# A change to a kernel

A Trainium2 kernel in Tile for eight cores. Each change is traced through the code before it is run; then its result is given, and at the end why.

## The inputs

From the reference program:

~~~python
kernel_name = 'mk_prb_d1_jaxref_r4_faa65b'
~~~

The reference program's inputs, by name, type and shape, before any split over the cores:

~~~text
L0_attn_x: bfloat16 [16, 512, 256]
L0_attn_Wq: bfloat16 [512, 256]
L0_attn_Wkv_down: bfloat16 [64, 256]
L0_attn_Wk_up: bfloat16 [512, 64]
L0_attn_Wv_up: bfloat16 [512, 64]
L0_attn_Wo: bfloat16 [256, 512]
L0_ffn_w_gate: bfloat16 [704, 256]
L0_ffn_w_up: bfloat16 [704, 256]
L0_ffn_w_down: bfloat16 [256, 704]
~~~

## The kernel

This version passes the check below.

~~~python
import concourse.bass as bass
from concourse import mybir
from concourse.kernels.custom_comms.mesh import tile_mesh_allgather_device
from concourse.libnrt import PhysicalAddress, get_dma_mask_from_physical, logical_to_physical_core_id
F32 = mybir.dt.float32
F16 = mybir.dt.float16
BF = mybir.dt.bfloat16
I32 = mybir.dt.int32
U16 = mybir.dt.uint16
A = mybir.AluOpType
AF = mybir.ActivationFunctionType
X = mybir.AxisListType.X
ALL = ("core_a", "core_b", "hbm")
GROUPS = [list(range(8))]
NT = 8
NH = 16
P1 = 4
ET = mybir.EngineType
MANUAL = {ET.PE, ET.DVE, ET.Activation, ET.Pool, ET.SP}
MAGIC = 1.5 * 2.0**22
NORM_ON_ACT = range(0, NH, 2)
def input_shard_spec():
    return {
        "L0_attn_x": (ALL, None, None),
        "L0_ffn_w_gate": (("core_a", "core_b"), "hbm"),
        "L0_ffn_w_up": (("core_a", "core_b"), "hbm"),
        "L0_ffn_w_down": (ALL, None),
    }
def gather_on_rank0(tc, cc, recv, out, mine):
    for arm in tc.SwitchCoreId([mybir.EngineType.Pool]):
        me = arm.logical % 8
        phys = [logical_to_physical_core_id(arm.logical - me + r, arm.node_id_4, trn_type="TRN2") for r in range(8)]
        masks = [get_dma_mask_from_physical(p, phys[0]) for p in phys]
        to = PhysicalAddress.from_phys(phys[0])
        cc.remote_dma(out[:, me], mine, remote_sem=recv, pid=to.pnc, routing_id=to.rid, dma_engine_mask=masks[me])
        if me == 0:
            cc.wait_inc(recv, sum(m.bit_count() for m in masks), acquire=[out])
def v16(ap):
    return ap.rearrange("p (b j) -> p b j", j=16)
def ajb(ap):
    return ap.rearrange("p (a j b) -> p a j b", a=4, j=16)
def bc(ap):
    return ap.rearrange("p (a b) -> p a b", a=4)[:, :, None, :].to_broadcast([128, 4, 16, 11])
def fp4_exponent(nc, y, e):
    nc.vector.tensor_scalar(e.bitcast(I32), y.bitcast(I32), 0x7F800000, None, A.bitwise_and)
    nc.vector.tensor_scalar(e, e, 1.0, MAGIC, A.max, A.mult)
def fp4_grid(nc, y, e, y3, out, scale_bc):
    nc.gpsimd.tensor_tensor(y, y, e, A.add)
    nc.gpsimd.tensor_tensor(y, y, e, A.subtract)
    nc.gpsimd.tensor_tensor(out, y3, scale_bc, A.mult)
def kernel(tc, ins, outs):
    nc = tc.nc
    out = outs[0]
    x = ins["L0_attn_x"]
    with (
        tc.sbuf_pool(name="const", bufs=1) as cp,
        tc.sbuf_pool(name="work", bufs=2) as wp,
        tc.sbuf_pool(name="pexp", bufs=3) as ep,
        tc.psum_pool(name="psA", bufs=2) as pA,
        tc.psum_pool(name="psB", bufs=3) as pB,
        tc.psum_pool(name="psC", bufs=3) as pC,
        tc.manual_schedule(engines=MANUAL),
    ):
        due, clock = [], [0]
        def later(n, f, *a):
            due.append((clock[0] + n, f, a))
        def tick():
            now = [d for d in due if d[0] <= clock[0]]
            due[:] = [d for d in due if d[0] > clock[0]]
            for _, f, a in now:
                f(*a)
            clock[0] += 1
        xb = cp.tile([128, NT, 256], BF, name="xb")
        xf = x[:, :, :].rearrange("b (t p) d -> p (b t) d", p=128)
        nc.sync.dma_start(out=xb[:, 0:2, :], in_=xf[:, 0:2, :])
        nc.scalar.dma_start(out=xb[:, 2:4, :], in_=xf[:, 2:4, :])
        wkv = cp.tile([64, 256], BF, name="wkv")
        nc.scalar.dma_start(out=wkv[:], in_=ins["L0_attn_Wkv_down"][:, :])
        wk = cp.tile([128, 4, 64], BF, name="wk")
        nc.scalar.dma_start(out=wk[:], in_=ins["L0_attn_Wk_up"][:, :].rearrange("(k p) m -> p k m", p=128))
        wq = cp.tile([128, 4, 256], BF, name="wq")
        nc.scalar.dma_start(out=wq[:], in_=ins["L0_attn_Wq"][:, :].rearrange("(k p) m -> p k m", p=128))
        for i in range(2, 4):
            nc.sync.dma_start(out=xb[:, 2 * i : 2 * i + 2, :], in_=xf[:, 2 * i : 2 * i + 2, :])
        wgu = cp.tile([88, 4, 128], BF, name="wgu")
        nc.sync.dma_start(out=wgu[:, 0:2, :], in_=ins["L0_ffn_w_gate"][:, :].rearrange("(h p) c -> p h c", p=88))
        nc.sync.dma_start(out=wgu[:, 2:4, :], in_=ins["L0_ffn_w_up"][:, :].rearrange("(h p) c -> p h c", p=88))
        wd = cp.tile([32, 704], BF, name="wd")
        nc.sync.dma_start(out=wd[:], in_=ins["L0_ffn_w_down"][:, :])
        wv = cp.tile([128, 4, 64], BF, name="wv")
        nc.sync.dma_start(out=wv[:], in_=ins["L0_attn_Wv_up"][:, :].rearrange("(k p) m -> p k m", p=128))
        wo = cp.tile([128, 2, 512], BF, name="wo")
        nc.sync.dma_start(out=wo[:], in_=ins["L0_attn_Wo"][:, :].rearrange("(k p) m -> p k m", p=128))
        warm = cp.tile([128, 512], BF, name="warm")
        nc.vector.memset(warm[:], 0.0)
        mhalf = cp.tile([128, 4], F32, name="mhalf")
        nc.vector.memset(mhalf[:], -0.5)
        idf = cp.tile([128, 128], F32, name="idf")
        nc.gpsimd.memset(idf[:], 0.0)
        nc.gpsimd.affine_select(
            out=idf[:], in_=idf[:], compare_op=A.not_equal, fill=1.0, base=0,
            pattern=[[-1, 128]], channel_multiplier=1,
        )
        idh = cp.tile([128, 128], F16, name="idh")
        idb = cp.tile([128, 128], BF, name="idb")
        dummy = cp.tile([128, 4], F32, name="dummy")
        nc.scalar.activation(dummy[:], mhalf[:], AF.Exp)
        LT = [cp.tile([128, 1024], F16, name=f"LT{i}") for i in range(2)]
        QA = [cp.tile([128, 8, 512], F16, name=f"QA{i}") for i in range(2)]
        LR = [slice(0, 64), slice(64, 128)]
        ZR = [slice(64, 128), slice(0, 64)]
        OR = [slice(64, 65), slice(0, 1)]
        for i in range(2):
            eng = (nc.vector, nc.gpsimd)[i]
            eng.memset(LT[i][ZR[i], :], 0.0)
            eng.memset(LT[i][OR[i], :], -1.0)
            for g in (0, 4):
                eng.memset(QA[i][ZR[i], g : g + 4, :], 0.0)
        Ln = cp.tile([128, NT, 65], F16, name="Ln")
        nc.gpsimd.memset(Ln[:, :, 64:65], 1.0)
        def warm_up(n):
            for _ in range(n):
                pwm = pB.tile([128, 512], F32, name="pwm", tag="B")
                nc.tensor.matmul(pwm[:], warm[:, 0:128], warm[:], start=True, stop=True)
        st = cp.tile([128, NT, 6], F32, name="st")
        mv = cp.tile([128, NT, 2], F32, name="mv")
        rstd = cp.tile([128, NT], F32, name="rstd")
        nmean = cp.tile([128, NT], F32, name="nmean")
        xn = cp.tile([128, NT, 256], F16, name="xn")
        xn32 = cp.tile([128, NT, 256], F32, name="xn32")
        xnT = cp.tile([128, 2, 1024], F16, name="xnT")
        def ln_stats(t):
            nc.vector.bn_stats(st[:, t, :], xb[:, t, :])
            nc.vector.bn_aggr(mv[:, t, :], st[:, t, :])
        def ln_rstd(hb):
            sl = slice(4 * hb, 4 * hb + 4)
            nc.vector.tensor_scalar(rstd[:, sl], mv[:, sl, 1], 1e-5, None, A.add)
            nc.gpsimd.tensor_tensor(rstd[:, sl], rstd[:, sl], mhalf[:], A.pow)
        def ln_xn(t):
            nc.vector.tensor_scalar(xn[:, t, :], xb[:, t, :], mv[:, t, 0:1], rstd[:, t : t + 1], A.subtract, A.mult)
        def ln_nmean(hb):
            sl = slice(4 * hb, 4 * hb + 4)
            nc.vector.scalar_tensor_tensor(nmean[:, sl], mv[:, sl, 0], -1.0, rstd[:, sl], A.mult, A.mult)
        def xn_transpose(hb):
            ts = range(4 * hb, 4 * hb + 4)
            for k in range(2):
                pt = pC.tile([128, 4, 128], F16, name="pt", tag="C")
                for t in ts:
                    nc.tensor.transpose(pt[:, t - 4 * hb, :], xn[:, t, k * 128 : k * 128 + 128], idh[:])
                nc.scalar.copy(xnT[:, k, hb * 512 : hb * 512 + 512], pt[:].rearrange("p a b -> p (a b)"))
        wkvT = cp.tile([128, 2, 128], F16, name="wkvT")
        Mw = cp.tile([128, 2, 4, 128], F16, name="Mw")
        def weights_qk():
            pw = pC.tile([128, 2, 64], BF, name="pw", tag="C")
            for k in range(2):
                nc.tensor.transpose(pw[:, k, :], wkv[:, k * 128 : k * 128 + 128], idb[0:64, 0:64])
            nc.scalar.copy(wkvT[:, :, 0:64], pw[:])
            nc.scalar.copy(wkvT[:, :, 64:128], pw[:])
            for par in range(2):
                pm = pA.tile([128, 2, 4, 64], F32, name="pm", tag="A")
                for mt in range(2):
                    for pr in range(4):
                        nc.tensor.matmul(
                            pm[:, mt, pr, :],
                            wq[64 * par : 64 * par + 64, pr, mt * 128 : mt * 128 + 128],
                            wk[64 * par : 64 * par + 64, pr, :],
                            start=True, stop=True,
                        )
                nc.scalar.mul(Mw[:, :, :, 64 * par : 64 * par + 64], pm[:], 0.125)
        def latents(b):
            tk = slice(b * 512, b * 512 + 512)
            pl = pA.tile([128, 512], F32, name="pl", tag="A")
            for k in range(2):
                nc.tensor.matmul(pl[:], wkvT[:, k, :], xnT[:, k, tk], start=(k == 0), stop=(k == 1))
            nc.vector.tensor_copy(LT[0][0:64, tk], pl[0:64, :])
            nc.scalar.copy(LT[1][64:128, tk], pl[64:128, :])
        def latents_n(b):
            pn = pA.tile([128, 4, 64], F32, name="pn", tag="A")
            for t in range(4):
                for k in range(2):
                    nc.tensor.matmul(
                        pn[:, t, :], xnT[:, k, (4 * b + t) * 128 : (4 * b + t + 1) * 128], wkvT[:, k, 0:64],
                        start=(k == 0), stop=(k == 1),
                    )
            nc.scalar.copy(Ln[:, 4 * b : 4 * b + 4, 0:64], pn[:])
        def queries(g):
            b, pr = divmod(g, 4)
            pq = pC.tile([128, 512], F32, name="pq", tag="C")
            for k in range(2):
                nc.tensor.matmul(
                    pq[:], Mw[:, k, pr, :], xnT[:, k, b * 512 : b * 512 + 512], start=(k == 0), stop=(k == 1)
                )
            nc.scalar.copy(QA[0][0:64, g, :], pq[0:64, :])
            nc.scalar.copy(QA[1][64:128, g, :], pq[64:128, :])
        wguq = cp.tile([88, 4, 128], F16, name="wguq")
        wdq = cp.tile([32, 704], F16, name="wdq")
        wsend = cp.tile([128, 544], F16, name="wsend")
        wall = cp.tile([128, 8, 544], F16, name="wall")
        nc.gpsimd.memset(wsend[64:128, 512:544], 0.0)
        wspec = {
            "gu": (88, 32, wgu[:].rearrange("p a b -> p (a b)")),
            "d": (32, 44, wd[:]),
        }
        wst = {}
        for tag, (P, NB, _) in wspec.items():
            F = NB * 16
            wst[tag] = [
                cp.tile([P, n], F32, name=f"w{i}_{tag}") for i, n in enumerate((NB, NB, F, F))
            ]
        def wq_scale(tag):
            P, NB, w = wspec[tag]
            am = wst[tag][0]
            nc.vector.tensor_reduce(am[:], v16(w), X, A.max, apply_absolute_value=True)
        def wq_inv(tag):
            am, iv, _, _ = wst[tag]
            nc.vector.tensor_scalar(am[:], am[:], 1.0 / 6.0, 1e-12, A.mult, A.max)
            nc.vector.reciprocal(iv[:], am[:])
        def wq_ratio(tag):
            P, NB, w = wspec[tag]
            am, iv, y, _ = wst[tag]
            nc.vector.tensor_scalar(iv[:], iv[:], 1.0 - 2.0**-22, None, A.mult)
            nc.gpsimd.tensor_tensor(v16(y[:]), v16(w), iv[:, :, None].to_broadcast([P, NB, 16]), A.mult)
        def wq_grid(tag):
            am, _, y, e = wst[tag]
            fp4_exponent(nc, y[:], e[:])
            if tag == "gu":
                fp4_grid(
                    nc, y[:], e[:], v16(y[:]), v16(wguq[:].rearrange("p a b -> p (a b)")),
                    am[:, :, None].to_broadcast([88, 32, 16]),
                )
            else:
                fp4_grid(
                    nc, y[:], e[:], y[:].rearrange("p (a b j) -> p a b j", a=4, j=16),
                    wdq[:].rearrange("p (a j b) -> p a b j", a=4, j=16),
                    am[:].rearrange("p (a b) -> p a b", a=4)[:, :, :, None].to_broadcast([32, 4, 11, 16]),
                )
        def send_gu():
            pg = pC.tile([128, 4, 88], F16, name="pg", tag="C")
            for i in range(4):
                nc.tensor.transpose(pg[:, i, :], wguq[:, i, :], idh[0:88, 0:88])
            nc.vector.tensor_copy(
                wsend[:, 0:352].rearrange("p (m j b) -> p m j b", m=2, j=16),
                pg[:].rearrange("p a b -> p (a b)").rearrange("p (m b j) -> p m j b", m=2, j=16),
            )
        def send_d():
            pd = pC.tile([128, 6, 32], F16, name="pd", tag="C")
            for c in range(6):
                n = 128 if c < 5 else 64
                nc.tensor.transpose(pd[0:n, c, :], wdq[:, c * 128 : c * 128 + n], idh[0:32, 0:32])
            ds = wsend[:, 352:544].rearrange("p (c o) -> p c o", c=6)
            nc.vector.tensor_copy(ds[:, 0:5, :], pd[:, 0:5, :])
            nc.vector.tensor_copy(ds[0:64, 5, :], pd[0:64, 5, :])
            later(1, send_all)
        def send_all():
            tile_mesh_allgather_device(tc, wall[:], wsend[:], "R p f -> S p R f", replica_groups=GROUPS)
        wak = wall[:].rearrange("p (a k) n -> p a k n", k=2)
        def w_up(m, k, hf):
            return wak[:, 2 * hf : 2 * hf + 2, k, 176 * m : 176 * m + 176]
        def w_down(c):
            return wall[:, :, 352 + 32 * c : 384 + 32 * c]
        woT = cp.tile([128, 4, 256], BF, name="woT")
        BT = cp.tile([128, 4, 256], F16, name="BT")
        def weights_vo(step):
            if step == 0:
                pwo = pC.tile([128, 4, 256], BF, name="pwo", tag="C")
                for dt_ in range(4):
                    for ot in range(2):
                        nc.tensor.transpose(
                            pwo[:, dt_, ot * 128 : ot * 128 + 128], wo[:, ot, dt_ * 128 : dt_ * 128 + 128], idb[:]
                        )
                nc.scalar.copy(woT[:], pwo[:])
                return
            half = step - 1
            pb = pC.tile([128, 2, 256], F32, name="pb", tag="C")
            for par in range(2):
                ps = slice(64 * par, 64 * par + 64)
                for i in range(2):
                    pr = 2 * half + i
                    nc.tensor.matmul(pb[ps, i, :], wv[ps, pr, :], woT[ps, pr, :], start=True, stop=True)
            nc.scalar.copy(BT[:, 2 * half : 2 * half + 2, :], pb[:])
        xq = cp.tile([128, NT, 256], F16, name="xq")
        xqT = cp.tile([128, 2, 1024], F16, name="xqT")
        def normal_x(t2):
            for t in (t2, t2 + 1):
                nc.scalar.activation(
                    xn32[:, t, :], xb[:, t, :], AF.Identity, bias=nmean[:, t : t + 1], scale=rstd[:, t : t + 1]
                )
        fl = "p t (b j) -> p (t b) j"
        def quant_x(t2):
            d3 = xn32[:, t2 : t2 + 2, :].rearrange(fl, j=16)
            am = wp.tile([128, 32], F32, name="am_x")
            nc.vector.tensor_reduce(am[:], d3, X, A.max, apply_absolute_value=True)
            later(1, quant_x1, t2, d3, am)
        def quant_x1(t2, d3, am):
            nc.vector.tensor_scalar(am[:], am[:], 1.0 / 6.0, 1e-12, A.mult, A.max)
            later(1, quant_x2, t2, d3, am)
        def quant_x2(t2, d3, am):
            iv = wp.tile([128, 32], F32, name="iv_x")
            nc.vector.reciprocal(iv[:], am[:])
            y = wp.tile([128, 512], F32, name="y_x")
            nc.gpsimd.tensor_tensor(v16(y[:]), d3, iv[:, :, None].to_broadcast([128, 32, 16]), A.mult)
            later(3, quant_x3, t2, am, y)
        def quant_x3(t2, am, y):
            e = wp.tile([128, 512], F32, name="e_x")
            fp4_exponent(nc, y[:], e[:])
            fp4_grid(
                nc, y[:], e[:], v16(y[:]), xq[:, t2 : t2 + 2, :].rearrange(fl, j=16),
                am[:, :, None].to_broadcast([128, 32, 16]),
            )
            later(6, xq_transpose, t2)
        def xq_transpose(t2):
            px = pC.tile([128, 2, 2, 128], F16, name="px", tag="C")
            for i in range(2):
                for k in range(2):
                    nc.tensor.transpose(px[:, k, i, :], xq[:, t2 + i, k * 128 : k * 128 + 128], idh[:])
            nc.scalar.copy(xqT[:, :, t2 * 128 : t2 * 128 + 256], px[:].rearrange("p k t c -> p k (t c)"))
        On = cp.tile([128, NT, 512], F16, name="On")
        OT = cp.tile([128, 4, 1024], F16, name="OT")
        mcs, PTs, pos_ = {}, {}, {}
        def head(h):
            g, par = divmod(h, 2)
            return g, par, g // 4, g % 4
        def s_max(h, qt):
            g, par, b, pr = head(h)
            if par == 0 and qt == 0:
                mcs[g] = wp.tile([128, 2, 4], F16, name="mc", bufs=3)
            ps = pB.tile([128, 512], F32, name="ps", tag="B")
            nc.tensor.matmul(
                ps[:], QA[par][:, g, qt:512:4], LT[par][:, b * 512 : b * 512 + 512], start=True, stop=True
            )
            return g, par, qt, ps
        def s_max_reduce(g, par, qt, ps):
            nc.vector.tensor_reduce(mcs[g][:, par, qt : qt + 1], ps[:], X, A.max)
            if qt == 3:
                nc.sync.dma_start(out=QA[par][OR[par], g, :], in_=mcs[g][:, par, :])
        def scores(h, kt):
            g, par, b, pr = head(h)
            if kt == 0:
                PTs[h] = ep.tile([128, 4, 512], F16, name="PT")
            sT = pA.tile([128, 512], F32, name="sT", tag="A")
            ks = slice((4 * b + kt) * 128, (4 * b + kt) * 128 + 128)
            nc.tensor.matmul(sT[:], LT[par][:, ks], QA[par][:, g, :], start=True, stop=True)
            nc.scalar.activation(PTs[h][:, kt, :], sT[:], AF.Exp)
        def av(h, qt):
            g, par, b, pr = head(h)
            if qt == 0:
                pos_[h] = pC.tile([128, 4, 65], F32, name="po", tag="C")
            for kt in range(4):
                nc.tensor.matmul(
                    pos_[h][:, qt, :], PTs[h][:, kt, qt * 128 : qt * 128 + 128], Ln[:, 4 * b + kt, :],
                    start=(kt == 0), stop=(kt == 3),
                )
            if qt == 3:
                rl = wp.tile([128, 4], F32, name="rl")
                nc.vector.reciprocal(rl[:], pos_[h][:, :, 64])
                later(1, norm, h, rl)
        def norm(h, rl):
            g, par, b, pr = head(h)
            po = pos_[h]
            hh = 2 * pr + par
            if h in NORM_ON_ACT:
                for q in range(4):
                    nc.scalar.mul(On[:, 4 * b + q, hh * 64 : hh * 64 + 64], po[:, q, 0:64], rl[:, q : q + 1])
            else:
                nc.vector.tensor_tensor(
                    On[:, 4 * b : 4 * b + 4, hh * 64 : hh * 64 + 64], po[:, :, 0:64],
                    rl[:, :, None].to_broadcast([128, 4, 64]), A.mult,
                )
            if h % 2 == 1:
                later(2, o_transpose, h // 2)
        def o_transpose(g):
            b, pr = divmod(g, 4)
            pot = pC.tile([128, 4, 128], F16, name="pot", tag="C")
            for qt in range(4):
                nc.tensor.transpose(pot[:, qt, :], On[:, 4 * b + qt, pr * 128 : pr * 128 + 128], idh[:])
            nc.scalar.copy(OT[:, pr, b * 512 : b * 512 + 512], pot[:].rearrange("p a b -> p (a b)"))
        def scores2(s, i):
            qh, h = s // 8, 8 + s % 8
            g, par, b, pr = head(h)
            if i == 0:
                PTs[NH + s] = ep.tile([128, 4, 256], F16, name="PT2")
            pool, tag = (pA, "A") if s < 6 or i == 0 else (pB, "B")
            sT = pool.tile([128, 2, 256], F32, name="sT2", tag=tag)
            for k in range(2):
                ks = slice((4 + 2 * i + k) * 128, (4 + 2 * i + k) * 128 + 128)
                nc.tensor.matmul(
                    sT[:, k, :], LT[par][:, ks], QA[par][:, g, 256 * qh : 256 * qh + 256], start=True, stop=True
                )
            nc.scalar.activation(PTs[NH + s][:, 2 * i : 2 * i + 2, :], sT[:], AF.Exp)
        def av2(s, i):
            qh, hh_ = s // 8, s % 8
            if i == 0:
                pos_[NH + s] = pC.tile([128, 2, 65], F32, name="po2", tag="C")
            po = pos_[NH + s]
            for kt in range(4):
                nc.tensor.matmul(
                    po[:, i, :], PTs[NH + s][:, kt, i * 128 : i * 128 + 128], Ln[:, 4 + kt, :],
                    start=(kt == 0), stop=(kt == 3),
                )
            if i == 1:
                rl = wp.tile([128, 2], F32, name="rl2")
                nc.vector.reciprocal(rl[:], po[:, :, 64])
                later(1, norm2, s, rl)
        def norm2(s, rl):
            qh, hh_ = s // 8, s % 8
            po = pos_[NH + s]
            t0 = 4 + 2 * qh
            if s % 2 == 0:
                for q in range(2):
                    nc.scalar.mul(On[:, t0 + q, hh_ * 64 : hh_ * 64 + 64], po[:, q, 0:64], rl[:, q : q + 1])
            else:
                nc.vector.tensor_tensor(
                    On[:, t0 : t0 + 2, hh_ * 64 : hh_ * 64 + 64], po[:, :, 0:64],
                    rl[:, :, None].to_broadcast([128, 2, 64]), A.mult,
                )
                later(2, o_transpose2, s % 8 // 2, qh)
        def o_transpose2(pr, qh):
            t0 = 4 + 2 * qh
            pot = pC.tile([128, 2, 128], F16, name="pot2", tag="C")
            for q in range(2):
                nc.tensor.transpose(pot[:, q, :], On[:, t0 + q, pr * 128 : pr * 128 + 128], idh[:])
            nc.scalar.copy(OT[:, pr, t0 * 128 : t0 * 128 + 256], pot[:].rearrange("p a b -> p (a b)"))
        hh = cp.tile([128, NT, 704], F16, name="hh")
        mine = cp.tile([128, NT, 256], BF, name="mine")
        acc = cp.tile([128, 2, 256], F32, name="acc")
        hqT_s = {}
        hq_s = [cp.tile([128, 768], BF, name=f"hq{i}") for i in range(3)]
        for i in range(3):
            nc.gpsimd.memset(hq_s[i][:, 704:768], 0.0)
        def ffn_up(t, hf):
            pgu = []
            for m, pool, tag in ((0, pA, "A"), (1, pC, "C")):
                p2 = pool.tile([128, 2, 176], F32, name="p2" + tag, tag=tag)
                for k in range(2):
                    nc.tensor.matmul(
                        p2[:], xqT[:, k, t * 128 : t * 128 + 128], w_up(m, k, hf), start=(k == 0), stop=(k == 1)
                    )
                pgu.append(p2)
            sg = wp.tile([128, 2, 176], F32, name="sg", bufs=3)
            nc.scalar.activation(sg[:], pgu[0][:], AF.Silu)
            later(1, ffn_h, t, hf, sg, pgu)
        def ffn_h(t, hf, sg, pgu):
            nc.vector.scalar_tensor_tensor(
                hh[:, t, 352 * hf : 352 * hf + 352].rearrange("p (a n) -> p a n", a=2),
                sg[:], 2.0**-7, pgu[1][:], A.mult, A.mult,
            )
        def ffn_quant(t):
            hm = wp.tile([128, 44], F32, name="hm", bufs=3)
            nc.vector.tensor_reduce(
                hm[:], hh[:, t, :].rearrange("p (a j b) -> p a b j", a=4, j=16), X, A.max, apply_absolute_value=True
            )
            later(1, ffn_quant1, t, hm)
        def ffn_quant1(t, hm):
            nc.vector.tensor_scalar(hm[:], hm[:], 2.0**21 / 6.0, 1e-12 * 2.0**14, A.mult, A.max)
            hi = wp.tile([128, 44], F32, name="hi", bufs=3)
            nc.vector.reciprocal(hi[:], hm[:])
            later(1, ffn_quant2, t, hm, hi)
        def ffn_quant2(t, hm, hi):
            hi16 = wp.tile([128, 44], F16, name="hi16", bufs=3)
            nc.vector.tensor_scalar(hi16[:], hi[:], 128.0, 60000.0, A.mult, A.min)
            yh = wp.tile([128, 704], F16, name="yh", bufs=3)
            nc.vector.tensor_tensor(ajb(yh[:]), ajb(hh[:, t, :]), bc(hi16[:]), A.mult)
            later(1, ffn_quant3, t, hm, yh)
        def ffn_quant3(t, hm, yh):
            yu = yh[:].bitcast(U16)
            nc.vector.tensor_scalar(yu, yu, 255, None, A.add)
            nc.vector.tensor_scalar(yu, yu, 0xFE00, None, A.bitwise_and)
            nc.gpsimd.tensor_tensor(ajb(hq_s[t % 3][:, 0:704]), ajb(yh[:]), bc(hm[:]), A.mult)
        def hq_transpose(t):
            pht = pC.tile([128, 6, 128], BF, name="pht", tag="C")
            for c in range(6):
                nc.tensor.transpose(pht[:, c, :], hq_s[t % 3][:, c * 128 : c * 128 + 128], idb[:])
            hqT = wp.tile([128, 6, 128], BF, name="hqT", bufs=4)
            if t < 5:
                nc.scalar.copy(hqT[:], pht[:])
            else:
                nc.vector.tensor_copy(hqT[:], pht[:])
            hqT_s[t] = hqT
        def ffn_down(t, prs):
            hqT = hqT_s.pop(t)
            pf = pC.tile([128, 256], F32, name="pf", tag="C")
            nc.tensor.matmul(pf[:], idb[:], xb[:, t, :], start=True, stop=False)
            for pr in prs:
                nc.tensor.matmul(pf[:], OT[:, pr, t * 128 : t * 128 + 128], BT[:, pr, :], start=False, stop=False)
            pf3 = pf[:].rearrange("p (r o) -> p r o", r=8)
            for c in range(6):
                nc.tensor.matmul(pf3, hqT[:, c, :], w_down(c), start=False, stop=(c == 5))
            if len(prs) == 4:
                nc.scalar.copy(mine[:, t, :], pf[:])
            else:
                nc.scalar.copy(acc[:, t - 6, :], pf[:])
        def attn_out(t, prs):
            pf = pC.tile([128, 256], F32, name="pf2", tag="C")
            for pr in prs:
                nc.tensor.matmul(
                    pf[:], OT[:, pr, t * 128 : t * 128 + 128], BT[:, pr, :], start=(pr == prs[0]), stop=(pr == prs[-1])
                )
            nc.vector.tensor_tensor(mine[:, t, :], pf[:], acc[:, t - 6, :], A.add)
        of = out[:, :, :].rearrange("(r b) (t p) d -> p r b t d", r=8, p=128)
        CH = ((0, 2), (2, 2), (4, 2), (6, 1), (7, 1))
        evs = {t0: cp.tile([128, 8, n, 256], BF, name=f"every{t0}") for t0, n in CH}
        def clear_out():
            for e in evs.values():
                nc.gpsimd.memset(e[:].bitcast(F32), 0.0)
        def send_out(i):
            t0, n = CH[i]
            gather_on_rank0(tc, cc, cc.sems[i], evs[t0][:], mine[:, t0 : t0 + n, :])
            if t0 < 6:
                later(6, store_out, i)
            else:
                store_out(i)
        def store_out(i):
            t0, n = CH[i]
            for t in range(n):
                nc.sync.dma_start(out=of[:, :, t0 // 4, t0 % 4 + t, :], in_=evs[t0][:, :, t, :])
        maxes = [(h, qt) for h in range(NH) for qt in range(4)]
        pend = []
        def next_max(n=1):
            for _ in range(n):
                if maxes:
                    pend.append(s_max(*maxes.pop(0)))
        def reduce_max(n=2):
            for _ in range(n):
                if pend:
                    s_max_reduce(*pend.pop(0))
        warm_up(12)
        nc.vector.tensor_copy(idb[:], idf[:])
        nc.vector.tensor_copy(idh[:], idf[:])
        weights_qk()
        warm_up(4)
        for t in range(4):
            ln_stats(t)
        ln_rstd(0)
        wq_scale("gu")
        for t in range(4):
            ln_xn(t)
        xn_transpose(0)
        wq_inv("gu")
        wq_scale("d")
        wq_ratio("gu")
        wq_inv("d")
        wq_ratio("d")
        latents(0)
        queries(0)
        next_max(3)
        ln_nmean(0)
        reduce_max(1)
        queries(1)
        next_max(1)
        latents_n(0)
        reduce_max(1)
        next_max(1)
        normal_x(0)
        reduce_max(1)
        next_max(1)
        reduce_max(1)
        next_max(1)
        later(0, wq_grid, "gu")
        later(1, wq_grid, "d")
        later(0, queries, 2)
        later(4, queries, 3)
        for t in range(4, 8):
            later(t - 3, ln_stats, t)
        later(5, ln_rstd, 1)
        later(8, ln_nmean, 1)
        for t in range(4, 8):
            later(6 + (t - 4) // 2, ln_xn, t)
        later(9, xn_transpose, 1)
        later(11, latents, 1)
        later(12, latents_n, 1)
        later(14, queries, 4)
        later(8, send_gu)
        later(11, send_d)
        for n in range(4):
            if n:
                later((0, 3, 9, 12)[n], normal_x, 2 * n)
            later((2, 5, 10, 13)[n], quant_x, 2 * n)
        for h in range(P1):
            for i in range(4):
                scores(h, i)
                reduce_max()
                if i == 3:
                    for qt in range(4):
                        later(2 + qt, av, h, qt)
                tick()
                next_max()
        later(4, clear_out)
        for t in range(NT):
            for hf in range(2):
                ffn_up(t, hf)
                reduce_max()
                tick()
                if (2 * t + hf) % 4 != 3:
                    next_max()
        for n in range(1, 4):
            later((1, 4, 8, 12)[n], queries, 4 + n)
        for n in range(3):
            later((16, 18, 20)[n], weights_vo, n)
        with tc.collective(replica_groups=GROUPS, shared_outs=[e[:] for e in evs.values()], sems=len(CH)) as cc:
            for t in range(NT):
                q = (1, 6, 11, 16, 20, 24, 28, 32)[t]
                later(q, ffn_quant, t)
                later(q + 7, hq_transpose, t)
                d = (25, 27, 29, 31, 38, 39, 42, 46)[t]
                later(d, ffn_down, t, range((4, 4, 4, 4, 4, 4, 1, 2)[t]))
                if t in (1, 3, 5):
                    later(d + 1, send_out, t // 2)
            for h in range(P1, 8):
                for i in range(4):
                    scores(h, i)
                    reduce_max()
                    if i == 3:
                        for qt in range(4):
                            later(2 + qt, av, h, qt)
                    tick()
                    next_max()
            for s in range(16):
                for i in range(2):
                    scores2(s, i)
                    reduce_max()
                    if i == 1:
                        for q in range(2):
                            later(2 + q, av2, s, q)
                    tick()
                    next_max()
            while due:
                tick()
            for t in (6, 7):
                attn_out(t, range(1 if t == 6 else 2, 4))
                send_out(t - 3)
~~~

## The check

Each version is built for the chip and then run in the instruction-level simulator with its race detector on. The run must end, and the outputs must be finite and agree with the reference within bounds. A version can fail by a data race, a semaphore race, a deadlock, NaN or inf, wrong values, a read of memory that it has not written, or a refusal by the build. The simulator fills memory that was never written with NaN and refuses most reads of bytes that still belong to an earlier tile. Tile gives a tile its slot at its first write; tiles of one tag take their slots in the order in which the code first writes them, while other ready work may be reordered; a deadlock over slots is found when the kernel is built. The race detector takes semaphore waits and drains, with what follows from them, as order. Queue order serves between TensorE's matmuls and transposes, except in the row-tile case below; on another engine it does not order a compute instruction's write after an earlier compute instruction's read, whatever the distance. It also counts as data races, when nothing orders them, two engines on one PSUM bank and 32-partition quadrant, reads included; two matmuls from different row tiles of one tiling mode into one bank and quadrant; and two Pool instructions in which different Q7 cores both read or both write the same 16 partitions, the cores being counted from each operand's start partition. A wait on an engine's compute instruction covers its earlier compute instructions. Most reads of SBUF or PSUM bytes last written under another tensor's name are refused, padding included.

## Change 1, to the kernel above

~~~diff
--- before.py
+++ after.py
@@ -18,7 +18,7 @@
 ET = mybir.EngineType
 MANUAL = {ET.PE, ET.DVE, ET.Activation, ET.Pool, ET.SP}
 MAGIC = 1.5 * 2.0**22
-NORM_ON_ACT = range(0, NH, 2)
+NORM_ON_ACT = range(NH)
 def input_shard_spec():
     return {
         "L0_attn_x": (ALL, None, None),
@@ -103,6 +103,8 @@
         )
         idh = cp.tile([128, 128], F16, name="idh")
         idb = cp.tile([128, 128], BF, name="idb")
+        mone = cp.tile([128, 44], F32, name="mone")
+        nc.vector.memset(mone[:], -1.0)
         dummy = cp.tile([128, 4], F32, name="dummy")
         nc.scalar.activation(dummy[:], mhalf[:], AF.Exp)
         LT = [cp.tile([128, 1024], F16, name=f"LT{i}") for i in range(2)]
@@ -405,7 +407,7 @@
             qh, hh_ = s // 8, s % 8
             po = pos_[NH + s]
             t0 = 4 + 2 * qh
-            if s % 2 == 0:
+            if s < 12:
                 for q in range(2):
                     nc.scalar.mul(On[:, t0 + q, hh_ * 64 : hh_ * 64 + 64], po[:, q, 0:64], rl[:, q : q + 1])
             else:
@@ -413,6 +415,7 @@
                     On[:, t0 : t0 + 2, hh_ * 64 : hh_ * 64 + 64], po[:, :, 0:64],
                     rl[:, :, None].to_broadcast([128, 2, 64]), A.mult,
                 )
+            if s % 2 == 1:
                 later(2, o_transpose2, s % 8 // 2, qh)
         def o_transpose2(pr, qh):
             t0 = 4 + 2 * qh
@@ -422,7 +425,7 @@
             nc.scalar.copy(OT[:, pr, t0 * 128 : t0 * 128 + 256], pot[:].rearrange("p a b -> p (a b)"))
         hh = cp.tile([128, NT, 704], F16, name="hh")
         mine = cp.tile([128, NT, 256], BF, name="mine")
-        acc = cp.tile([128, 2, 256], F32, name="acc")
+        acc = cp.tile([128, 4, 256], F32, name="acc")
         hqT_s = {}
         hq_s = [cp.tile([128, 768], BF, name=f"hq{i}") for i in range(3)]
         for i in range(3):
@@ -453,14 +456,12 @@
         def ffn_quant1(t, hm):
             nc.vector.tensor_scalar(hm[:], hm[:], 2.0**21 / 6.0, 1e-12 * 2.0**14, A.mult, A.max)
             hi = wp.tile([128, 44], F32, name="hi", bufs=3)
-            nc.vector.reciprocal(hi[:], hm[:])
-            later(1, ffn_quant2, t, hm, hi)
-        def ffn_quant2(t, hm, hi):
+            nc.gpsimd.tensor_tensor(hi[:], hm[:], mone[:], A.pow)
             hi16 = wp.tile([128, 44], F16, name="hi16", bufs=3)
-            nc.vector.tensor_scalar(hi16[:], hi[:], 128.0, 60000.0, A.mult, A.min)
+            nc.gpsimd.tensor_scalar(hi16[:], hi[:], 128.0, 60000.0, A.mult, A.min)
             yh = wp.tile([128, 704], F16, name="yh", bufs=3)
-            nc.vector.tensor_tensor(ajb(yh[:]), ajb(hh[:, t, :]), bc(hi16[:]), A.mult)
-            later(1, ffn_quant3, t, hm, yh)
+            nc.gpsimd.tensor_tensor(ajb(yh[:]), ajb(hh[:, t, :]), bc(hi16[:]), A.mult)
+            later(3, ffn_quant3, t, hm, yh)
         def ffn_quant3(t, hm, yh):
             yu = yh[:].bitcast(U16)
             nc.vector.tensor_scalar(yu, yu, 255, None, A.add)
@@ -488,14 +489,18 @@
             if len(prs) == 4:
                 nc.scalar.copy(mine[:, t, :], pf[:])
             else:
-                nc.scalar.copy(acc[:, t - 6, :], pf[:])
+                nc.scalar.copy(acc[:, t - 4, :], pf[:])
+        pf2s = {}
         def attn_out(t, prs):
-            pf = pC.tile([128, 256], F32, name="pf2", tag="C")
+            if prs[0] == 0:
+                pf2s[t] = pB.tile([128, 256], F32, name="pf2", tag="B")
+            pf = pf2s[t]
             for pr in prs:
                 nc.tensor.matmul(
-                    pf[:], OT[:, pr, t * 128 : t * 128 + 128], BT[:, pr, :], start=(pr == prs[0]), stop=(pr == prs[-1])
-                )
-            nc.vector.tensor_tensor(mine[:, t, :], pf[:], acc[:, t - 6, :], A.add)
+                    pf[:], OT[:, pr, t * 128 : t * 128 + 128], BT[:, pr, :], start=(pr == 0), stop=(pr == 3)
+                )
+            if prs[-1] == 3:
+                nc.vector.tensor_tensor(mine[:, t, :], pf[:], acc[:, t - 4, :], A.add)
         of = out[:, :, :].rearrange("(r b) (t p) d -> p r b t d", r=8, p=128)
         CH = ((0, 2), (2, 2), (4, 2), (6, 1), (7, 1))
         evs = {t0: cp.tile([128, 8, n, 256], BF, name=f"every{t0}") for t0, n in CH}
@@ -597,14 +602,20 @@
         for n in range(3):
             later((16, 18, 20)[n], weights_vo, n)
         with tc.collective(replica_groups=GROUPS, shared_outs=[e[:] for e in evs.values()], sems=len(CH)) as cc:
-            for t in range(NT):
-                q = (1, 6, 11, 16, 20, 24, 28, 32)[t]
+            for i in range(NT):
+                t = (i + 4) % 8
+                q = (1, 4, 8, 12, 15, 18, 21, 24)[i]
                 later(q, ffn_quant, t)
-                later(q + 7, hq_transpose, t)
-                d = (25, 27, 29, 31, 38, 39, 42, 46)[t]
-                later(d, ffn_down, t, range((4, 4, 4, 4, 4, 4, 1, 2)[t]))
-                if t in (1, 3, 5):
+                later(q + 8, hq_transpose, t)
+                d = (12, 15, 19, 23, 26, 29, 32, 35)[i]
+                later(d, ffn_down, t, range(4 if t < 4 else 0))
+                if t in (1, 3):
                     later(d + 1, send_out, t // 2)
+            later(38, attn_out, 4, range(4))
+            later(39, attn_out, 5, range(4))
+            later(40, send_out, 2)
+            later(46, attn_out, 6, range(2))
+            later(47, attn_out, 7, range(2))
             for h in range(P1, 8):
                 for i in range(4):
                     scores(h, i)
@@ -626,5 +637,5 @@
             while due:
                 tick()
             for t in (6, 7):
-                attn_out(t, range(1 if t == 6 else 2, 4))
+                attn_out(t, range(2, 4))
                 send_out(t - 3)
~~~

### Trace

1. Hunks in order.
 - `NORM_ON_ACT = range(NH)`: every head's `norm` goes to ScalarE. It reads `po` (tag C) and writes `On`.
 - `mone`: new const tile [128,44] F32, memset to -1.0 on VectorE.
 - `norm2`: ScalarE for `s < 12`, VectorE after that; the transpose is still queued for odd s.
 - `acc` goes from 2 to 4 slots, 2048 to 4096 bytes per partition.
 - `ffn_quant1/2` are merged. The reciprocal becomes a Pool pow, and the clamp and the `yh` product move to Pool. `ffn_quant3` comes 3 ticks later.
 - `ffn_down` writes `acc[:, t - 4]`. `attn_out` uses tag B, can be split, and keeps `pf2s[t]`.
 - The schedule visits t = 4,5,6,7,0,1,2,3 with new ticks, and the tail does `range(2, 4)`.

2. `norm` on ScalarE. `nc.vector.reciprocal(rl[:], pos_[h][:, :, 64])` and the ScalarE muls read the same PSUM bank. Could the two engines meet there? Each mul takes `rl[:, q : q + 1]` as scale, which that reciprocal writes, so the dependence orders them. For h=5 the muls write `On` columns 64..127 of pr 2, disjoint from h=4. No conflict.

3. `norm2`. s=11 goes to ScalarE, s=12..15 to VectorE. The odd test now sits outside the if, so s=1,3,...,15 each queue one `o_transpose2`. s=12 and 13 both write on VectorE before the pr 2 transpose reads. All eight transposes are queued.

4. `mone` and Pool operands. `nc.vector.memset(mone[:], -1.0)` covers all 44 columns, matching `hm[:]` [128,44]. The Pool pow on F32 has the same form as `rstd` with `mhalf`. The Pool `tensor_scalar` (mult, min) is elementwise on SBUF. The `yh` product has the [128,4,16,11] shape and the `bc` broadcast that `ffn_quant3` already gives Pool. No operand is in PSUM, as the Trainium skill's GPSIMD page demands, and every operand starts at partition 0, so each core keeps to its own 16 partitions.

5. Values. `hm` is floored at 1e-12·2^14 ≈ 1.6e-8, so pow gives at most about 6e7; times 128, it is clamped to 60000 before F16. No inf or zero base occurs. A last-bit difference from the reciprocal is far below the F16 rounding of `hi16` that was already there.

6. Quantisation ticks, relative to the collective's start. q = 1,4,8,12,15,18,21,24; quant1 at q+1, quant3 at q+4, transpose at q+8.
 - First, t=4: 1, 2, 5, 9, down 12.
 - Middle, t=0: 15, 16, 19, 23, down 26.
 - Last, t=3: 24, 25, 28, 32, down 35.
 Is `hh` complete? The last `ffn_h` (t=7, hf=1) fires at tick 0 and t=7 is reduced at tick 12. `hm` lives about 4 ticks with starts 3 or 4 apart, so two are live of three; `yh` likewise.

7. `hq_s[t % 3]` in the new order is 1,2,0,1,0,1,2,0. The tightest reuse is t=6 then t=0 on slot 0: t=6 is transposed at 16, t=0 written at 19. Slot 1: t=7 transposed at 20, t=1 written at 22. The last, t=3 on slot 0, is written at 28 after t=0's transpose at 23. Tile adds the waits. Columns 704:768 keep their memset.

8. `ffn_down` with empty prs. `range(0)` leaves the idb matmul with start and six w_down matmuls, the last with `stop=(c == 5)`: a closed group. `len(prs)` is 0, so `acc` slots 0..3 are written at ticks 12, 15, 19, 23, before the adds. For t<4, are OT and BT ready? Head 7 scores end at tick 15, av runs 17..20, norm 21, transpose 23; `weights_vo` ends at 20; t=0 reads at 26.

9. `attn_out` inputs. For s, scores end at T = 16+2s+1, av2 at T+2 and T+3, norm2 T+4, transpose T+6. s=7: T=31, transpose 37, and `attn_out(4)` runs at 38. s=11: T=39, transpose 45, and the halves for t=6 and 7 run at 46 and 47. s=15: T=47, transpose 53, inside `while due`; the `range(2, 4)` calls follow. Nothing is read before it is written.

10. Tag B, three slots: can the open `pf2` tiles starve it? The 64 maxes run out by about tick 29 (35 before the collective, 29 in it), so only `scores2` with i=1 shares it. Order at the end: sT2(14,1) at 45, pf2[6] at 46, sT2(15,1) before tick 47, pf2[7] at 47. pf2[7] needs a slot freed by the Exp of sT2(14,1), already issued. No B tile follows. pf2[4] and pf2[5] free on their adds in ticks 38 and 39. The manual queues follow program order, and with no B tile behind pf2[7] no cycle forms.

11. Accumulation across the split. pr 0 starts, pr 3 stops, and only TensorE touches the bank between. `first_mm` clears written-bits only in its own bank and written quadrants, as the Trainium skill's PSUM page states, and pf2[6], sT2 and pf2[7] lie in three banks. The partial sum survives.

12. Tag C, three slots. Two `po2` tiles can overlap for one tick, because av2(s+1,0) is queued before norm2(s). `po` is held until its norm; others such as pht, pf and pot2 are copied out immediately, so three likely suffice; `pf2` leaving C only eases this.

13. Sends. send_out(0) at 30 follows t=0 at 26 and t=1 at 29; send_out(1) at 36 follows 32 and 35; send_out(2) at 40 follows 38 and 39; (3) and (4) come in the tail. Each keeps `cc.sems[i]`, one use apiece. store_out(2) falls at 46. `clear_out` stays before the collective. The helper that signals readiness is not printed, but its use is unchanged.

14. Space per partition: const 163,360, work 24,960, pexp 18,432, total 206,752 bytes against about 208 KiB. Growth is 2,240 bytes; about 6,080 remain for anything the all-gather helper takes.

15. Weighing: no fault emerged. The riskiest new access is the half-open pf2[6]/pf2[7] in tag B. The line `pool, tag = (pA, "A") if s < 6 or i == 0 else (pB, "B")` closes it, leaving one score tile between them. Residual doubt is the Pool tensor_scalar and the helper's unseen space. The forecast is a pass.

Verdict before the run: it passes the check (chance of passing: 86 in 100).

### Result

The version passed the check.

## Why change 1 passed

A near version deadlocked:

~~~text
concourse.bass_interp.DeadlockException: Deadlock detected!
Tile pot2_3590 (needed by I-3591, InstMatmult from kernel.py::424) is waiting for a slot of tag 'C' of pool 'psC' (bufs=3); all of that tag's slots are held by pf2_3555, pf2_3570, po2_3585.
If the tiles on a line above must be live at the same time, raise bufs= for their tag or give some of them another tag.
Core 0, ins I-3592, InstMatmult from kernel.py::424 deadlocked waiting for instruction I-3591, InstMatmult from kernel.py::424 to start in instruction I-3592
Core 0, ins I-3593, InstTensorCopy from kernel.py::425 deadlocked waiting for instruction I-3592, InstMatmult from kernel.py::424 to complete in instruction I-3593
[cut]
~~~

From that version to this one:

~~~diff
--- before.py
+++ after.py
@@ -494,5 +494,5 @@
         def attn_out(t, prs):
             if prs[0] == 0:
-                pf2s[t] = pC.tile([128, 256], F32, name="pf2", tag="C")
+                pf2s[t] = pB.tile([128, 256], F32, name="pf2", tag="B")
             pf = pf2s[t]
             for pr in prs:
~~~

The riskiest place is the split accumulation: `attn_out` for t=6 and t=7 opens a `pf2` tile with `range(2)` at ticks 46 and 47 and closes it only with `range(2, 4)` after `while due`. Each open tile holds a slot until the closing add. The line that keeps this right is `pf2s[t] = pB.tile([128, 256], F32, name="pf2", tag="B")`.

The near version took these tiles from tag C (`bufs=3`). Its message names `pf2_3555`, `pf2_3570` and `po2_3585` as holders and `pot2_3590` as waiting. By the printed schedule these are likely t=6, t=7, the `po2` of s=15, and the transpose for s=13. At tick 49, `av2(15, 0)` is queued ahead of `o_transpose2` for s=13. Its `po2` can take the slot that `norm2` of s=14 frees. That `po2` then needs `av2(15, 1)` at tick 50, behind the waiting transpose on TensorE. Both `pf2` tiles close later still. No slot can come free.

In tag B the last other tile is the score tile of s=15, freed by an `AF.Exp` that needs neither `pf2`. Tag C keeps three slots for `po2` and `pot2`. The deciding rule, from the code and the message: a tile held open must not starve a tag on which earlier queued work of the same engine depends.

On a chip. No chip run of this version is shown, and a pass in the simulator leaves that open.

The trace in hindsight. The forecast was right. Step 10 decided it: its tick list for tag B and its finding that no B tile follows `pf2[7]` both hold. Step 7 is false where it says "The tightest reuse is t=6 then t=0 on slot 0": that gap is 16 to 19, three ticks, while slot 1 goes from t=7's transpose at 20 to t=1's write at 22, two ticks. Step 12's "`pf2` leaving C only eases this" is false: with the halves kept open and tag C at three slots, this order deadlocks if `pf2` stays in C, as the near run shows. The pass settles, for the build, step 14's doubt about room for the all-gather helper, and for the simulator the Pool `tensor_scalar`; step 13 leaned on a different unprinted helper, the one that signals readiness for the sends.

To carry over. When an accumulation is split so that its PSUM tile stays open across other scheduled work, list every tile of its tag first written before it closes, and check that the remaining slots can be freed by work not queued behind a waiting tile on the same engine.
